# A change to a kernel

A Trainium2 kernel in raw Bass. Each change is traced through the code before it is run; then its result is given, and at the end why.

## The inputs

From the reference program:

~~~python
kernel_name = 'mk_recurrent_d2_jaxref_r4_5d888d'
~~~

The reference program's inputs, by name, type and shape:

~~~text
L0_attn_x: float32 [4, 2048, 256]
L0_attn_A_log: float32 [256, 16]
L0_attn_W_delta: float32 [256, 256]
L0_attn_b_delta: float32 [256]
L0_attn_W_B: float32 [256, 16]
L0_attn_W_C: float32 [256, 16]
L0_attn_D_skip: float32 [256]
L0_attn_norm_weight: float32 [256]
L0_ffn_Ws1: float32 [256, 128]
L0_ffn_Ws2: float32 [128, 256]
L0_ffn_W1: float32 [8, 256, 128]
L0_ffn_W2: float32 [8, 128, 256]
L0_ffn_Wr: float32 [256, 8]
L1_attn_Wq: float32 [256, 256]
L1_attn_bq: float32 [256]
L1_attn_Wk: float32 [256, 256]
L1_attn_bk: float32 [256]
L1_attn_Wv: float32 [256, 256]
L1_attn_bv: float32 [256]
L1_attn_Wp: float32 [256, 256]
L1_attn_bp: float32 [256]
L1_attn_lambda_q1: float32 [8, 1, 16]
L1_attn_lambda_k1: float32 [8, 1, 16]
L1_attn_lambda_q2: float32 [8, 1, 16]
L1_attn_lambda_k2: float32 [8, 1, 16]
L1_ffn_Wg: float32 [8, 256]
L1_ffn_W1: float32 [8, 256, 1024]
L1_ffn_W2: float32 [8, 512, 256]
~~~

## The kernel

This version passes the check below. Parts that the changes do not touch are left out, as marked.

~~~python
import numpy as np
import concourse.bass as bass
from concourse import mybir
from contextlib import ExitStack
from collections import namedtuple
F32 = mybir.dt.float32
BF16 = mybir.dt.bfloat16
F16 = mybir.dt.float16
I32 = mybir.dt.int32
U32 = mybir.dt.uint32
ALU = mybir.AluOpType
ACT = mybir.ActivationFunctionType
AX_X = mybir.AxisListType.X
P = 128
B, L, D = 4, 2048, 256
NS = 16
# ... lines 17 to 20 left out
BANK = 512
# ... lines 22 to 36 left out
PART_EXP, ROW_EXP = 13, 15
# ... lines 38 to 45 left out
        for n, after in zip(nums, nums[1:] + [None]):
# ... lines 47 to 52 left out
def turnover(nc, done, nxt, io, m):
    with ExitStack() as ctx:
# ... lines 55 to 78 left out
        relu = [m.sT[:, 0, bass.ts(n, BANK)] for n in range(4)]
        top, oh, pos, base, tmp, fidx = m.top, m.oh, m.lg, m.base, m.tmp, m.fidx
        POS_DONE = 14
        first = done is None
        with nc.Block() as block:
            @block.sync
            def _(sp):
                if first:
                    return
                x1 = io.x1[done:done + 1, :, :].rearrange("o (i p) d -> p (o i) d", p=P)
# ... lines 89 to 92 left out
                for g in range(4):
                    sp.wait_ge(s.v_out, 4 * (g + 1))
                    sp.dma_start(io.vp[:, bass.ts(g, 4), H1 * done:H1 * (done + 1), :].rearrange("p i h c -> p i (h c)"), vs[:, g % 2, :, 0:D]).then_inc(v_st[g % 2], 16)
                for n in range(16):
                    if n == 8:
                        sp.wait_ge(s.gated, 2)
                        sp.dma_start(io.places[done:done + 1, :, :, :].rearrange("o p k i -> (o p) k i"), m.gidx).then_inc(s.kept, 16)
                        sp.dma_start(io.gates[done:done + 1, :, :, :].rearrange("o p k i -> (o p) k i"), m.gate).then_inc(s.kept, 16)
                    w, k, g = n // 8, n // 4 % 2, n % 4
                    sp.wait_ge(s.q2, n + 1)
                    dst = (io.qp, io.kp)[w][done:done + 1, 8 * k:8 * k + 8, :, :, bass.ts(g, BANK)].rearrange("o h d n t -> (o h d) n t")
# ... lines 104 to 111 left out
            def _(pe):
                def turn_y(lo, hi):
                    for i in range(lo, hi):
                        if i >= 8 and i % 2 == 0:
                            pe.wait_ge(s.g, i - 6)
                        for k in range(KD):
                            mm = pe.transpose(m.bank[i // 2 % 4][:, (i % 2) * D + k * P:(i % 2) * D + (k + 1) * P], m.sT[:, k, bass.ts(i, P)], m.ident[:])
                        mm.then_inc(s.turned_y, 1)
                def turn_r():
                    for n in range(8):
# ... lines 122 to 125 left out
                        for q in range(4):
                            mm = pe.transpose(m.bank[4 + n % 4][:, bass.ts(q, P)], xr[:, 4 * g + q, bass.ts(k, P)], m.ident[:])
                        mm.then_inc(s.turned_r, 1)
                def deltas(lo, hi):
                    for j in range(lo, hi):
# ... lines 131 to 136 left out
                        for c in range(KD):
                            mm = pe.matmul(m.bank[4 + j % 4], m.wd[:, c, bass.ts(k, P)], m.xrT[:, c, bass.ts(g, BANK)],
                                           start=(c == 0), stop=(c == KD - 1))
                        mm.then_inc(s.z, 1)
                def bcs():
                    for g in range(4):
                        pe.wait_ge(s.zb, g + 5)
                        for c in range(KD):
                            mm = pe.matmul(m.bank[4 + g][0:96, :], m.wbc[:, c, :], m.xrT[:, c, bass.ts(g, BANK)],
                                           start=(c == 0), stop=(c == KD - 1))
                        mm.then_inc(s.bc, 1)
                def turn_x(lo, hi):
                    for n in range(lo, hi):
# ... lines 150 to 155 left out
                        for q in range(4):
                            mm = pe.transpose(m.bank[4 + n % 4][:, bass.ts(q, P)], x0[:, 4 * g + q, bass.ts(k, P)], m.ident[:])
                        mm.then_inc(s.turned_x, 1)
                def turn_n():
                    for n in range(8):
# ... lines 161 to 166 left out
                        for q in range(4):
                            mm = pe.transpose(m.bank[n % 4][:, bass.ts(q, P)], xn[:, 4 * g + q, bass.ts(k, P)], m.ident[:])
                        mm.then_inc(s.turned_n, 1)
                def values():
                    for i in range(TILES):
# ... lines 172 to 176 left out
                        for c in range(KD):
                            mm = pe.matmul(m.bank[i % 4][:, 0:VW], m.xnT[:, c, bass.ts(i, P)], m.wvg[:, c, :],
                                           start=(c == 0), stop=(c == KD - 1))
                        mm.then_inc(s.v, 1)
                def counts():
# ... lines 182 to 184 left out
                    pe.matmul(m.bank[0][:, 0:TILES * E1], m.before, chosen, start=True, stop=True)
                    pe.matmul(m.bank[1][:, 0:TILES * E1], m.ones, chosen, start=True, stop=True).then_inc(s.counts, 1)
                def router():
                    for i in range(TILES):
                        for c in range(KD):
                            mm = pe.matmul(m.bank[4][:, bass.ts(i, E0)], m.x0T[:, c, bass.ts(i, P)], m.wr[:, c, :],
                                           start=(c == 0), stop=(c == KD - 1))
                    mm.then_inc(s.logit, 1)
                def shared():
# ... lines 194 to 196 left out
                    for g in range(4):
                        if g == 3:
                            pe.wait_ge(s.relu, 1)
                        for c in range(KD):
                            mm = pe.matmul(m.bank[5 + g % 3], m.ws1[:, c, :], m.x0T[:, c, bass.ts(g, BANK)],
# ... lines 202 to 205 left out
                    for i in range(TILES):
# ... lines 207 to 211 left out
                        pe.matmul(m.bank[5 + i % 3][:, 0:D], relu[i // 4][:, bass.ts(i % 4, P)], m.ws2,
                                  start=True, stop=True).then_inc(s.out, 1)
                def projections(lo, hi):
                    for n in range(lo, hi):
# ... lines 216 to 222 left out
                        for c in range(KD):
                            mm = pe.matmul(m.bank[(n + 2) % 4], (m.wq, m.wk)[w][:, c, bass.ts(k, P)], m.xnT[:, c, bass.ts(g, BANK)],
                                           start=(c == 0), stop=(c == KD - 1))
                        mm.then_inc(s.proj, 1)
                def column_sums():
                    pe.wait_ge(s.squares, 2)
                    for w in range(2):
                        for c in range(KD):
                            mm = pe.matmul(m.bank[0][:, bass.ts(w, D)], m.ones, m.wsq[:, w, bass.ts(c, D)], start=(c == 0), stop=(c == KD - 1))
# ... lines 232 to 259 left out
                if nxt is not None:
                    pe.wait_ge(s.pmax, 1)
                    pe.matmul(m.bank[4][0:1, 0:1], m.pmax, m.ones[:, 0:1], start=True, stop=True).then_inc(s.count, 1)
            @block.vector
            def _(dve):
# ... lines 265 to 284 left out
                def prep_norm():
                    for i in range(TILES):
                        if not first:
                            dve.wait_ge(s.silu, i // 4 + 1)
                        dve.tensor_scalar(x0[:, i, :], xp[:, i, :], pm[:, i, 0:1], psm[:, 1, i:i + 1],
                                          ALU.subtract, ALU.mult).then_inc(s.x0, 1)
# ... lines 291 to 293 left out
                def sums(g):
# ... lines 295 to 297 left out
                    for i in range(4 * g, 4 * g + 4):
                        dve.wait_ge(s.turned_y, i // 2 * 2 + 2)
                        dve.tensor_tensor(sig[:, i, :], sig[:, i, :], m.bank[i // 2 % 4][:, (i % 2) * D:(i % 2 + 1) * D], ALU.mult).then_inc(s.g, 1)
# ... lines 301 to 311 left out
                def norm():
# ... lines 313 to 318 left out
                    for i in range(TILES):
                        dve.tensor_scalar(xn[:, i, :], m.x[:, i, :], mv[:, i, 0:1], sm[:, 1, i:i + 1],
                                          ALU.subtract, ALU.mult).then_inc(s.xn, 1)
# ... lines 322 to 331 left out
                def split_high():
                    dve.wait_ge(s.p1, 1)
                    dve.tensor_tensor(r1, bcx, m.bc3[:], ALU.subtract).then_inc(s.r1, 1)
                def split_low():
# ... lines 336 to 338 left out
                    dve.tensor_tensor(m.bc3[64:96, :], r1[64:96, :], p2[64:96, :], ALU.subtract).then_inc(s.r2, 1)
# ... lines 340 to 347 left out
                def values_out():
                    dve.wait_ge(s.stored, 32)
                    dve.wait_ge(s.xn, TILES)
                    for i in range(TILES):
# ... lines 352 to 356 left out
                        dve.tensor_tensor(vs[:, q % 2, i % 4, :], m.bank[i % 4][:, 0:VW], m.bvg, ALU.add).then_inc(s.v_out, 1)
# ... lines 358 to 374 left out
                def place_rows():
                    dve.wait_ge(s.counts, 1)
                    then(dve.tensor_copy(m.count.rearrange("p e i -> p i e"), m.bank[1][:, 0:TILES * E1].rearrange("p (i e) -> p i e", e=E1)))
# ... lines 378 to 382 left out
                    then(dve.tensor_tensor(pos, base[:, :, 0:TILES].rearrange("p e i -> p i e"),
                                           m.bank[0][:, 0:TILES * E1].rearrange("p (i e) -> p i e", e=E1), ALU.add))
                    assert n_chain[0] == POS_DONE
                    for k in range(2):
                        place, keep, slot, near = (tmp[:, 4 * k + q, :] for q in range(4))
                        then(dve.tensor_tensor(oh[:, k, :, :], oh[:, k, :, :], pos, ALU.mult))
                        then(dve.tensor_reduce(place, oh[:, k, :, :], AX_X, ALU.add))
# ... lines 390 to 397 left out
                        then(dve.tensor_tensor(m.dgate[:, k, :], top[:, :, k], top[:, :, 1 - k], ALU.subtract))
# ... lines 399 to 403 left out
                def shared_top():
                    lg = m.lg
                    dve.wait_ge(s.logit, 1)
                    dve.tensor_copy(lg[:].rearrange("p i e -> p (i e)"), m.bank[4][:, 0:TILES * E0]).then_inc(s.lgt, 1)
# ... lines 408 to 411 left out
                    dve.tensor_tensor(t[:, 0, :], m.top[:, :, 1], m.top[:, :, 0], ALU.subtract).then_inc(s.diff, 1)
                def shared_prob():
# ... lines 414 to 422 left out
                    dve.tensor_reduce(m.pmax, m.prob.rearrange("p i e -> p (i e)"), AX_X, ALU.max).then_inc(s.pmax, 1)
                def shared_out():
                    dve.wait_ge(s.turned_x, 8)
                    for i in range(TILES):
                        dve.wait_ge(s.out, i + 1)
                        dve.tensor_copy(m.nat[:, i, :], m.bank[5 + i % 3][:, 0:D]).then_inc(s.acc, 1)
                def split_projections(lo, hi):
                    for n in range(lo, hi):
                        w, k = n // 8, n // 4 % 2
                        dve.wait_ge(s.q1, n + 1)
                        dve.scalar_tensor_tensor(parts[1][:, n % QBUFS, :], m.bank[(n + 2) % 4], (m.bq, m.bk)[w][:, k:k + 1], parts[0][:, n % QBUFS, :],
                                                 ALU.add, ALU.subtract).then_inc(s.q2, 1)
                def bound_projections():
# ... lines 436 to 439 left out
                    then(dve.tensor_reduce(m.qkn[:, 2:4], m.bqk, AX_X, ALU.max))
                    dve.wait_ge(s.colsum, 1)
                    then(dve.tensor_reduce(m.qkn[:, 0:2], m.bank[0].rearrange("p (w n) -> p w n", w=2), AX_X, ALU.max))
# ... lines 443 to 504 left out
                if nxt is not None:
                    dve.wait_ge(s.count, 1)
                    dve.tensor_copy(m.taken, m.bank[4][0:1, 0:1]).then_inc(s.flag, 1)
            @block.scalar
            def _(act):
# ... lines 510 to 518 left out
                def prep_rms():
                    for i in range(TILES):
                        act.wait_ge(s.prr, 1)
                        act.wait_ge(s.x0, i + 1)
                        act.activation(xr[:, i, :], x0[:, i, :], ACT.Identity, scale=psm[:, 5, i:i + 1]).then_inc(s.xr, 1)
                def evac_r():
                    for n in range(8):
                        g, k = n // KD, n % KD
                        act.wait_ge(s.turned_r, n + 1)
                        act.activation(m.xrT[:, k, bass.ts(g, BANK)], m.bank[4 + n % 4], ACT.Identity, scale=m.nw[:, k:k + 1]).then_inc(s.ev_r, 1)
                def biased(lo, hi):
                    for j in range(lo, hi):
                        k, g = j // 4, j % 4
                        act.wait_ge(s.z, j + 1)
                        act.activation(m.lnd[:, k, bass.ts(g, BANK)], m.bank[4 + j % 4], ACT.Identity, bias=m.bd[:, k:k + 1]).then_inc(s.zb, 1)
# ... lines 534 to 536 left out
                def bc_out():
                    if not first:
                        act.wait_ge(s.turned_y, TILES)
                    for g in range(4):
                        act.wait_ge(s.bc, g + 1)
                        act.copy(bcx[:, bass.ts(g, BANK)], m.bank[4 + g][0:96, :]).then_inc(s.bcx, 1)
# ... lines 543 to 545 left out
                def evac_x(lo, hi):
                    for n in range(lo, hi):
# ... lines 548 to 551 left out
                        act.copy(m.x0T[:, k, bass.ts(g, BANK)], m.bank[4 + n % 4]).then_inc(s.ev_x, 1)
                def evac_n():
                    for n in range(8):
                        g, k = n // KD, n % KD
                        act.wait_ge(s.turned_n, n + 1)
                        act.copy(m.xnT[:, k, bass.ts(g, BANK)], m.bank[n % 4]).then_inc(s.ev_n, 1)
                def soft():
                    for k in range(KD):
                        act.wait_ge(s.t_abs, k + 1)
                        act.activation(t1[:, k, :], t1[:, k, :], ACT.Exp, scale=-1.0).then_inc(s.t_exp, 1)
# ... lines 562 to 564 left out
                def tanhs():
                    for k in range(KD):
                        act.wait_ge(s.sp, k + 1)
                        act.activation(m.lnd[:, k, :], m.lnd[:, k, :], ACT.Tanh, scale=1.0 / HALFSPAN, bias=m.eps[:, 2:3]).then_inc(s.th, 1)
# ... lines 569 to 575 left out
                def roots_out():
                    for k in range(KD):
# ... lines 578 to 580 left out
                        act.activation(t1[:, k, :], m.lnd[:, k, :], ACT.Exp, scale=0.5).then_inc(s.sq, 1)
# ... lines 582 to 584 left out
                def hidden():
                    act.wait_ge(s.r1, 1)
                    for g in range(4):
                        act.wait_ge(s.hid, g + 1)
                        act.activation(relu[g], m.bank[5 + g % 3], ACT.Relu).then_inc(s.relu, 1)
# ... lines 590 to 595 left out
                def split_projections(lo, hi):
                    if lo == 0 and nxt is not None:
                        act.wait_ge(s.r2, 2)
                    for n in range(lo, hi):
# ... lines 600 to 603 left out
                        act.activation(parts[0][:, n % QBUFS, :], m.bank[(n + 2) % 4], ACT.Identity, bias=(m.bq, m.bk)[w][:, k:k + 1]).then_inc(s.q1, 1)
# ... lines 605 to 651 left out
            def _(pool):
# ... lines 653 to 669 left out
                pool.wait_ge(io.scattered, (done + 1) * 16 * 2 * TILES)
        s.clear()
UNITS = 2 * KD * NS
def scan_batch(nc, b, io, m):
    with ExitStack() as ctx:
# ... lines 675 to 680 left out
        LO, HI = slice(0, SPLIT), slice(SPLIT, HALF)
        def unit(i):
            half, k, n = i // (KD * NS), i // NS % KD, i % NS
            return half * HALF, k, n
        with nc.Block() as block:
            @block.sync
            def _(sp):
                def load(dst, at):
                    sp.dma_start(dst, io.x[at:at + 1, :, :].rearrange("o (i p) d -> p (o i) d", p=P)).then_inc(s.x_in, 16)
# ... lines 690 to 699 left out
            def _(pe):
                def spread(dst, row, t0):
                    for q in range(2):
                        mm = pe.matmul(dst[:, q, :], m.sel[:, bass.ts(row, P)], m.bc3[:, t0 + BANK * q:t0 + BANK * (q + 1)],
# ... lines 704 to 717 left out
                def skip(i, q):
                    t0, k, n = unit(i)
                    pe.matmul(y[:, q, :], m.dskip[:, k, :], m.xrT[:, k, t0 + BANK * q:t0 + BANK * (q + 1)],
# ... lines 721 to 725 left out
                for i in range(UNITS):
# ... lines 727 to 733 left out
                    for q in range(2):
                        mm = pe.matmul(y[:, q, :], m.ident[:], hc[i % 2][:, bass.ts(q, BANK)],
                                       start=(i % NS == 0), stop=True, skip_group_check=True)
                    mm.then_inc(s.y_added, 1)
                    if i % NS in SKIP_AT:
                        skip(i, SKIP_AT.index(i % NS))
            @block.scalar
            def _(act):
# ... lines 742 to 746 left out
                def inverse(i):
# ... lines 748 to 750 left out
                    act.activation(inv[i % 2], m.lnd[:, k, t0:t0 + HALF], ACT.Sigmoid, scale=-1.0,
                                   bias=m.ainv[:, k, n:n + 1]).then_inc(s.inv, 1)
                def decay(i):
# ... lines 754 to 756 left out
                    act.activation(flat(pdec), m.lnd[:, k, t0:t0 + HALF], ACT.Tanh, scale=-0.5,
# ... lines 758 to 828 left out
def routed_expert(nc, e, m):
    with ExitStack() as ctx:
        s = stage_sems(nc, ctx, "routed", "hid relu sq out acc")
        relu = [m.work[:, bass.ts(n, BANK)] for n in range(4)]
        sq = [m.work[:, bass.ts(n, BANK)] for n in range(4, 8)]
        with nc.Block() as block:
            @block.tensor
            def _(pe):
                for g in range(4):
                    for c in range(KD):
                        mm = pe.matmul(m.bank[g][:, :], m.w1[:, c, :], m.x0T[:, c, bass.ts(g, BANK)],
                                       start=(c == 0), stop=(c == KD - 1))
                    mm.then_inc(s.hid, 1)
                for i in range(TILES):
# ... lines 843 to 845 left out
                    pe.matmul(m.bank[4 + i % 4][:, 0:D], sq[i // 4][:, bass.ts(i % 4, P)], m.w2[:],
                              start=True, stop=True).then_inc(s.out, 1)
            @block.scalar
            def _(act):
                for g in range(4):
                    act.wait_ge(s.hid, g + 1)
                    act.activation(relu[g], m.bank[g][:, :], ACT.Relu).then_inc(s.relu, 1)
# ... lines 853 to 855 left out
            def _(dve):
                for i in range(TILES):
                    dve.wait_ge(s.out, i + 1)
                    dve.scalar_tensor_tensor(m.nat[:, i, :], m.bank[4 + i % 4][:, 0:D], m.prob[:, i, bass.ds(e, 1)],
# ... lines 860 to 871 left out
def build_first_layer(nc, io):
    with ExitStack() as ctx:
# ... lines 874 to 903 left out
        sb("before", [P, P]); sb("eid", [P, E1]); sb("count", [P, E1, TILES])
# ... lines 905 to 916 left out
        with ExitStack() as c2:
            with nc.Block() as block:
                @block.scalar
                def _(act):
                    for g in range(4):
                        act.dma_start(x_first[:, bass.ts(g, 4), :], io.x[0:1, bass.ts(g, BANK), :].rearrange("o (i p) d -> p (o i) d", p=P)).then_inc(x_in[g], 16)
# ... lines 923 to 959 left out
                        dve.tensor_scalar(m.dskip[:, k, :], m.ident[:], m.ds[:, k:k + 1], None, ALU.mult)
                    dve.tensor_scalar(m.ainv[:], m.alog[:], -1.0, LN2, ALU.mult, ALU.add)
                    dve.tensor_scalar(m.adec[:], m.alog[:], -0.5, LN2 / 2, ALU.mult, ALU.add)
        s.clear()
        ps = ctx.enter_context(nc.psum_tensor("l0_ps", [P, 8, BANK], F32))
        t["bank"] = [ps[:, i, :] for i in range(8)]
        t["pair"] = [ps[:, 2 * i:2 * i + 2, :] for i in range(4)]
        m = named(**t)
        turnover(nc, None, 0, io, m)
        for b in range(B):
            taken = nc.values_load(m.taken, min_val=0, max_val=P)
            with nc.If(taken > 0):
                with nc.Fori(0, E0) as e:
                    load_expert(nc, io.W1[bass.ts(e, 1), :, :].rearrange("o d f -> (o d) f"),
                                io.W2[bass.ts(e, 1), :, :].rearrange("o f d -> (o f) d"), m)
                    routed_expert(nc, e, m)
            scan_batch(nc, b, io, m)
            turnover(nc, b, b + 1 if b + 1 < B else None, io, m)
LAMBDA_INIT = 0.8
HEADS = B * H1
STACK = 3 * HD
QB, QG = 1024, 256
KT = L // P
# ... lines 983 to 997 stand in the diff
        def part(src, n):
            return src[bass.ds(h, 1), :, n, :].rearrange("o d t -> (o d) t")
        both = src_q[bass.ds(h, 1), :, :, :].rearrange("o d n t -> n (o d) t")
        for r in range(2):
            row = 64 * r
            sp.dma_start(m.qs[row:row + 2 * HD, buf, :], both).then_inc(a.loaded, 16)
            sp.dma_start(m.qs[row + 2 * HD:row + STACK, buf, :], part(src_q, 0)).then_inc(a.loaded, 16)
            for at, n in ((0, 0), (HD, 0), (2 * HD, 1)):
                sp.dma_start(m.ks[row + at:row + at + HD, buf, :], part(src_k, n)[:, bass.ts(r, HALF)]).then_inc(a.loaded, 16)
    def load_v(h, buf):
        sp.dma_start(m.vst[:, buf, :, 0:HD], io.vp[:, :, bass.ds(h, 1), :].rearrange("p i o c -> p i (o c)")).then_inc(a.v_loaded, 16)
    def rows(step, half, buf):
        sp.wait_ge(a.mlo, step + 1)
# ... lines 1011 to 1017 stand in the diff
        s = stage_sems(nc, ctx, "exp", "squares norms limits scales scales_step whi wlo turned xhi xlo hid gelu prod hhi hlo out y split spread ones ident_in lam_in late_in lam_prod lam_sum lam_low lam_ex lam_diff lam_mean")
        xl, st = (io.xg0, io.xg1), (io.yg0, io.yg1)
        FIRST, TURN, HID, Y = m.pair[0], m.bank[2], m.bank[3:6], m.bank[6:8]
        RT, MT = ROWS // P, I1 // P
        PEAK_AT, HIGH_AT, LOW_AT = 4, 11, 12
        PREPARE, DIVIDE = 2, 3
        W1, W2 = slice(0, WIDE1), slice(WIDE1, WIDE1 + WIDE2)
        AFTER_ALL = PEAK_AT + 16
        P1, P2, R1, A1, A2, IA, HB, IY = 2, 3, 4, 6, 7, 8, 9, 10
        def peaks(n):
            return 2 * (n - PEAK_AT) if PEAK_AT <= n < AFTER_ALL else None
        def peaks_before(n):
            return 2 * (min(max(n, PEAK_AT), AFTER_ALL) - PEAK_AT)
        def factor(e, at):
            return m.factors[:, e % 2, at:at + 1]
        def hid_bank(n, mt, half):
            return HID[(2 * MT * n + 2 * mt + half) % 3]
        with nc.Block() as block:
            @block.sync
            def _(sp):
                load, load_v, rows = attention_loads(sp, io, m, a)
                def next_weights(e):
                    sp.wait_ge(s.wlo, 2 * e)
                    load_weights(sp, io, m, e)
                load_rows(sp, io, m, 0)
                sp.dma_start(m.ident, io.ident).then_inc(s.ident_in, 16)
                load_weights(sp, io, m, 0)
                load_rows(sp, io, m, 1)
                next_weights(1)
                sp.wait_ge(s.split, 5)
                for r in range(2):
                    sp.dma_start(m.bp3[:, r, :], m.bpart).then_inc(s.spread, 16)
                sp.wait_ge(a.init, 5)
                load(0, 0)
                sp.wait_ge(a.loaded, LOAD)
                load(1, 1)
                load_v(0, 0)
                next_weights(2)
                next_weights(3)
                rows(0, 0, 0)
                for e in range(4, E1):
# ... lines 1059 to 1065 stand in the diff
                def rows_out(n):
                    pool.wait_ge(s.y, n + 1)
                    pool.dma_start(io.yd[bass.ts(n, ROWS), :].rearrange("(p r) d -> p r d", p=P), m.yout[:, n % 2, :, :]).then_inc(st[n % 2], 16)
                pool.memset(m.E[:, 3, :, :], 1.0).then_inc(a.init, 1)
                pool.wait_ge(a.init, 1)
                pool.memset(m.vst, 0.0).then_inc(a.init, 1)
                pool.wait_ge(a.init, 2)
                pool.memset(m.vst[:, :, :, HD:HD + 1], 1.0).then_inc(a.init, 1)
                pool.wait_ge(a.init, 3)
                pool.memset(m.ks[32:64, :, :], 2.0 ** ROW_EXP).then_inc(a.init, 1)
                pool.wait_ge(a.init, 4)
                pool.memset(m.ks[96:128, :, :], 2.0 ** ROW_EXP).then_inc(a.init, 1)
                pool.wait_ge(a.init, 5)
                for n in range(BLOCKS):
                    if n + 2 < BLOCKS:
                        pool.wait_ge(s.turned, KD * (n + 1))
                        load_rows(pool, io, m, n + 2)
                    if n:
                        rows_out(n - 1)
                rows_out(BLOCKS - 1)
                for j in range(2):
                    pool.wait_ge(st[j], 16 * (BLOCKS // 2))
            @block.tensor
            def _(pe):
                def norms(e, n):
# ... lines 1091 to 1097 left out
                    for c in range(2 * KD):
                        pe.matmul(FIRST[:, 0, :], m.ones, m.wsq[:, bass.ts(c, BANK)], start=(c == 0), stop=(c == 2 * KD - 1))
# ... lines 1100 to 1112 left out
                def hidden(n, mt):
                    w, x = n // PER % 2, n % 2
                    for half in range(2):
                        i = MT * n + mt
                        if half == 0 and i >= 2:
                            pe.wait_ge(s.prod, i - 1)
                        if half == 1 and i >= 1:
                            pe.wait_ge(s.gelu, i)
                        for k in range(KD):
                            col = 2 * I1 * k + I1 * half + P * mt
                            for wpart, xpart in ((0, 0), (0, 1), (1, 0)):
                                mm = pe.matmul(hid_bank(n, mt, half), m.wparts[:, w, wpart, col:col + P], m.xt[:, x, xpart, k, :],
# ... lines 1125 to 1138 left out
                def peak(job):
# ... lines 1140 to 1145 left out
                    for r in range(2):
                        row = slice(64 * r, 64 * r + STACK)
                        mm = pe.matmul(FIRST[:, r, :], peak_queries(m, row, 0, i), m.ks[row, 0, bass.ts(kh, BANK)], start=True, stop=True)
# ... lines 1149 to 1153 left out
                for n in range(BLOCKS):
# ... lines 1155 to 1158 left out
                    first = peaks(n)
# ... lines 1160 to 1178 left out
            def _(act):
# ... lines 1180 to 1182 left out
                def weights_high(e):
# ... lines 1184 to 1186 left out
                    for part, at in ((W1, A1), (W2, A2)):
                        act.activation(m.wparts[:, e % 2, 0, part], m.wst[:, part], ACT.Copy, scale=factor(e, at)).then_inc(s.whi, 1)
                def rows_high(n, k):
# ... lines 1190 to 1192 left out
                    act.activation(m.xt[:, n % 2, 0, k, :], TURN, ACT.Copy, scale=2.0 ** X_EXP).then_inc(s.xhi, 1)
                def gelu(n, mt):
# ... lines 1195 to 1198 left out
                    act.activation(m.g[:, mt % 2, :], hid_bank(n, mt, 0), ACT.Gelu, scale=factor(n // PER, IA)).then_inc(s.gelu, 1)
# ... lines 1200 to 1212 left out
                for n in range(BLOCKS):
# ... lines 1214 to 1230 left out
                    if n == HIGH_AT:
                        act.wait_ge(a.mfin, 1)
                        act.activation(m.mrow[:, 0, :], m.mx[:], ACT.Copy, scale=-(2.0 ** -ROW_EXP)).then_inc(a.mhi, 1)
            @block.vector
            def _(dve):
                def scales(e):
                    f = m.factors[:, e % 2, :]
                    bits = lambda ap: ap.bitcast(I32)
                    done = [12 * e]
                    def then(ins):
                        done[0] += 1
                        ins.then_inc(s.scales_step, 1)
                        dve.wait_ge(s.scales_step, done[0])
                    dve.wait_ge(s.norms, e + 1)
                    then(dve.tensor_reduce(f[:, 0:1], FIRST[:, 0, :], AX_X, ALU.max))
                    then(dve.tensor_reduce(f[:, 1:2], FIRST[:, 1, 0:D], AX_X, ALU.max))
# ... lines 1247 to 1258 left out
                def weights_low(e):
                    for k, (part, at) in enumerate(((W1, A1), (W2, A2))):
                        dve.wait_ge(s.whi, 2 * e + k + 1)
                        dve.scalar_tensor_tensor(m.wparts[:, e % 2, 1, part], m.wst[:, part], factor(e, at), m.wparts[:, e % 2, 0, part],
                                                 ALU.mult, ALU.subtract).then_inc(s.wlo, 1)
                def rows_low(n, k):
                    dve.wait_ge(s.xhi, KD * n + k + 1)
                    dve.scalar_tensor_tensor(m.xt[:, n % 2, 1, k, :], TURN, 2.0 ** X_EXP, m.xt[:, n % 2, 0, k, :], ALU.mult, ALU.subtract).then_inc(s.xlo, 1)
# ... lines 1267 to 1273 left out
                def hidden_low(n, mt):
                    dve.wait_ge(s.hhi, MT * n + mt + 1)
                    dve.tensor_tensor(m.ht[:, n % 2, 1, mt, :], m.h[:, mt % 2, :], m.ht[:, n % 2, 0, mt, :], ALU.subtract).then_inc(s.hlo, 1)
# ... lines 1277 to 1281 left out
                def first_peak(job):
                    dve.wait_ge(a.ring, job + 1)
                    dve.tensor_reduce(m.mpart[:, job // 16, job % 16:job % 16 + 1], FIRST.rearrange("p a b -> p (a b)"), AX_X, ALU.max).then_inc(a.ring_free, 1)
                    if job == 15:
                        dve.wait_ge(a.ring_free, job + 1)
                        dve.tensor_reduce(m.mx[:], m.mpart[:, 0, :].rearrange("p (i c) -> p i c", c=2), AX_X, ALU.max).then_inc(a.mfin, 1)
                def first_low_row(n):
                    if n == LOW_AT:
                        dve.wait_ge(a.mhi, 1)
                        dve.scalar_tensor_tensor(m.mrow[:, 1, :], m.mx[:], -(2.0 ** -ROW_EXP), m.mrow[:, 0, :], ALU.mult, ALU.subtract).then_inc(a.mlo, 1)
                def mix_sums():
# ... lines 1293 to 1296 left out
                    for n in range(2):
                        dve.tensor_reduce(m.lsum[:, n, :], m.lam[:, 2 * n, :].rearrange("p (h d) -> p h d", d=HD), AX_X, ALU.add).then_inc(s.lam_sum, 1)
                    dve.wait_ge(s.lam_sum, 2)
                    dve.tensor_scalar(m.lsum[:, 2:4, :], m.lsum[:, 0:2, :], 5.0, None, ALU.min).then_inc(s.lam_low, 1)
                def mix_mean():
                    dve.wait_ge(s.lam_ex, 1)
                    dve.tensor_tensor(m.lsum[:, 0, :], m.lsum[:, 4, :], m.lsum[:, 5, :], ALU.subtract).then_inc(s.lam_diff, 1)
# ... lines 1304 to 1306 left out
                    dve.tensor_reduce(m.lm[:, 0:1], m.lsum[:, 1, :], AX_X, ALU.add).then_inc(s.lam_mean, 1)
                    dve.wait_ge(s.lam_mean, 1)
                    dve.tensor_scalar(m.nlam, m.lm[:, 0:1], -1.0 / 8, None, ALU.mult).then_inc(s.lam_mean, 1)
                def bias_parts():
# ... lines 1311 to 1313 left out
                    dve.tensor_tensor(m.brest[:, 0, :], m.brow, m.bpart[:, 0, :], ALU.subtract).then_inc(s.split, 1)
# ... lines 1315 to 1317 left out
                    dve.tensor_tensor(m.brest[:, 1, :], m.brest[:, 0, :], m.bpart[:, 1, :], ALU.subtract).then_inc(s.split, 1)
# ... lines 1319 to 1326 left out
                for n in range(BLOCKS):
                    first = peaks(n)
# ... lines 1329 to 1354 left out
def combine_experts(pool, io, m, s, load_sums, load_piece, divide):
    PACE = 7
    LOAD_BEHIND, DIVIDE_BEHIND = (4, 9, 13), (5, 10, 14)
    PARTS = TILES // FT
    moved = [0]
    def store_piece(done, i):
        b, part = done // PARTS, done % PARTS
        pool.dma_start(io.f[b:b + 1, :, part, i * D:(i + 1) * D].rearrange("o p n -> (o p) n"), m.fsum[:, i, :]).then_inc(m.moved, 16)
        moved[0] += 16
    pool.memset(m.units, 1.0).then_inc(m.gate_ready, 1)
    pool.wait_ge(m.gate_ready, 1)
    for b in range(B):
        pool.dma_start(m.gidx, io.places[b:b + 1, :, :, :].rearrange("o p k i -> (o p) k i")).then_inc(m.looked_up, 16)
        pool.dma_start(m.gate_in, io.gates[b:b + 1, :, :, :].rearrange("o p k i -> (o p) k i")).then_inc(m.looked_up, 16)
        pool.wait_ge(m.looked_up, 32 * (b + 1))
        pool.tensor_tensor(m.gate, m.gate_in, m.units, ALU.mult).then_inc(m.gate_ready, 1)
        for part in range(PARTS):
            done = PARTS * b + part
            for i in range(FT):
                for k in range(2):
                    n = 2 * i + k
                    pool.wait_ge(s.mfin, PACE * done + n * PACE // (2 * FT) + 1)
                    place = m.gidx[:, k, FT * part + i:FT * part + i + 1]
                    pool.indirect_dma_start(m.y[:, k, i, :], None, io.yd, bass.IndirectOffsetOnAxis(ap=place, axis=0),
                                            bounds_check=SLOTS - 1, oob_is_err=False).then_inc(m.moved, 16)
                    moved[0] += 16
                    if done and n % 2 == 0:
                        store_piece(done - 1, i)
                    if done - 1 in LOAD_BEHIND:
                        load_piece(LOAD_BEHIND.index(done - 1), n)
            pool.wait_ge(m.gate_ready, b + 2)
            pool.wait_ge(m.moved, moved[0])
            gates = m.gate[:, :, bass.ts(part, FT)].unsqueeze(3).to_broadcast([P, 2, FT, D])
            pool.tensor_tensor(m.y, m.y, gates, ALU.mult).then_inc(m.gated, 1)
            pool.wait_ge(m.gated, done + 1)
            pool.tensor_tensor(m.fsum, m.y[:, 0, :, :], m.y[:, 1, :, :], ALU.add).then_inc(m.summed, 1)
            pool.wait_ge(m.summed, done + 1)
            if done in LOAD_BEHIND:
                load_sums(LOAD_BEHIND.index(done))
            if done in DIVIDE_BEHIND:
                divide(DIVIDE_BEHIND.index(done))
    for i in range(FT):
        store_piece(PARTS * B - 1, i)
# ... lines 1398 to 1408 stand in the diff
    def drained(t, l):
        return CHUNKS * t + l + 1 + EX0
    with nc.Block() as block:
        @block.sync
        def _(sp):
            def store(t, slot, half, par):
                sp.wait_ge(s.o_copy, t + 1)
                for g in range(4):
                    sp.dma_start(io.ot[bass.ds(slot, 1), :, half * QB + QG * g:half * QB + QG * (g + 1)].rearrange("o c t -> (o c) t"),
                                 m.osb[32 * g:32 * g + HD + 1, par, :]).then_inc(o_st[par], 16)
            load, load_v, rows = attention_loads(sp, io, m, s)
            with sp.Fori(0, HEADS // 4) as g:
                for j in range(4):
                    h = 4 * g + j
                    sp.wait_ge(s.loaded, LOAD * (h + 2))
                    sp.wait_ge(s.score, PAIRS * (2 * h) + 1)
                    load((h + 2) % HEADS, (j + 2) % 4)
                    sp.wait_ge(s.v_loaded, 16 * (h + 1))
                    sp.wait_ge(s.av, SLOTS_A * (2 * h) + 1 + AV0)
                    sp.sem_inc(s.v_free, 1)
                    load_v((h + 1) % HEADS, (j + 1) % 2)
                    rows(2 * h + 1, 1, j)
                    store(2 * h, h, 1, 0)
                    rows(2 * h + 2, 0, (j + 1) % 4)
                    store(2 * h + 1, h + 1, 0, 1)
            store(2 * HEADS, HEADS, 1, 0)
            sp.wait_ge(s.loaded, LOAD * (HEADS + 2))
            sp.wait_ge(s.v_loaded, 16 * (HEADS + 1))
            sp.wait_ge(s.mrow, ROW * (2 * HEADS + 1))
            sp.wait_ge(o_st[0], 64 * (HEADS + 1) + OS0)
            sp.wait_ge(o_st[1], 64 * HEADS + OS0)
        @block.gpsimd
        def _(pool):
            def load_sums(b):
                h0, stored = b * H1 + 1, H1 * (b + 1)
                pool.wait_ge(o_st[0], 64 * (stored + 1) + OS0)
                pool.wait_ge(o_st[1], 64 * stored + OS0)
                if b:
                    pool.wait_ge(m.rec_out, 16 * b)
                pool.dma_start(m.sums, io.ot[h0:h0 + H1, HD, :].rearrange("h (a t) -> h a t", t=QG)).then_inc(m.sums_in, 16)
            def load_piece(b, n):
                h0, k, cols = b * H1 + 1, n // 4, bass.ts(n % 4, BANK)
                pool.dma_start(m.nT[:, b, k, cols], io.ot[h0 + 8 * k:h0 + 8 * k + 8, 0:HD, cols].rearrange("h c t -> h c t")).then_inc(m.n_in, 16)
            def divide(b):
                pool.wait_ge(m.recip, b + 1)
                pool.dma_start(io.rec[b:b + 1, :, :].rearrange("o h (a t) -> (o h a) t", t=QG), m.sums).then_inc(m.rec_out, 16)
                pool.wait_ge(m.rec_out, 16 * (b + 1))
                for q in range(4):
                    for k in range(KD):
                        pool.dma_start(m.rec[:, k, :], io.rec[b, 8 * k:8 * k + 8, bass.ts(q, BANK)].unsqueeze(1).to_broadcast([8, HD, BANK])).then_inc(m.n_in, 16)
                    done = 4 * b + q + 1
                    pool.wait_ge(m.n_in, 128 * (b + 1) + 32 * done)
                    part = m.nT[:, b, :, bass.ts(q, BANK)]
                    pool.tensor_tensor(part, part, m.rec, ALU.mult).then_inc(m.divided, 1)
                    pool.wait_ge(m.divided, done)
                    pool.tensor_tensor(m.rec[:, 0, :], part[:, 1, :], m.nlam.to_broadcast([P, BANK]), ALU.mult).then_inc(m.scaled, 1)
                    pool.wait_ge(m.scaled, done)
                    pool.tensor_tensor(part[:, 0, :], part[:, 0, :], m.rec[:, 0, :], ALU.add).then_inc(m.mixed, 1)
                    pool.wait_ge(m.mixed, done)
            combine_experts(pool, io, m, s, load_sums, load_piece, divide)
            pool.dma_start(m.f0, io.f[0:1, :, :, :].rearrange("o p g (i d) -> (o p) (g i) d", d=D)).then_inc(m.early, 16)
            pool.dma_start(m.x10, io.x1[0:1, :, :].rearrange("o (i p) d -> p (o i) d", p=P)).then_inc(m.early, 16)
            pool.wait_ge(m.early, 32)
        @block.tensor
        def _(pe):
            def peak(i, kh, buf, n, wait):
                pe.wait_ge(s.ring_free, wait)
                for r in range(2):
                    row = slice(64 * r, 64 * r + STACK)
                    mm = pe.matmul(ring[n % 2][:, r, :], peak_queries(m, row, buf, i), m.ks[row, buf, bass.ts(kh, BANK)], start=True, stop=True)
                mm.then_inc(s.ring, 1)
            def scores(sl, hf, t, j, half):
                l = 4 * sl + 2 * hf
                pe.wait_ge(s.ex, drained(t, l - 2))
                for r in range(2):
                    row = slice(64 * r, 64 * r + STACK + 2)
                    mm = pe.matmul(score_bank(t, l + r), m.ks[row, j, bass.ts(sl, P)], m.qs[row, j, half * QB + hf * BANK:half * QB + (hf + 1) * BANK],
                                   start=True, stop=True)
                mm.then_inc(s.score, 1)
            def values(sl, kk, par):
                for q in range(4):
                    mm = pe.matmul(O[32 * q:32 * q + 32, :], m.vst[:, par, SLOTS_A * kk + sl, :], m.E[:, sl % 4, kk, bass.ts(q, QG)],
# ... lines 1491 to 1493 left out
            for q in range(4):
                pe.matmul(O[32 * q:32 * q + 32, :], m.vst[:, 1, q, :], m.E[:, 3, 0, bass.ts(q, QG)],
                          start=True, stop=True, skip_group_check=True)
            def step(h, t, j, half):
                u, local = 2 * j + half, 0
# ... lines 1499 to 1501 left out
                pe.wait_ge(s.mrow, ROW * (t + 1))
                if half == 0:
                    pe.wait_ge(s.loaded, LOAD * (h + 2))
                    pe.wait_ge(s.v_loaded, 16 * (h + 1))
                for sl in range(SLOTS_A):
                    for hf in range(2):
                        peak(8 * half + sl, hf, nxt, PRO + local, w())
                        local += 1
                        scores(sl, hf, t, j, half)
# ... lines 1511 to 1513 left out
                            pe.wait_ge(s.ex, drained(t - 1, 4 * (SLOTS_A - 1) + 2 + hf))
                        if sl == 1 and hf == 0:
                            pe.wait_ge(s.o_copy, t + 1)
                        values((sl - 1) % SLOTS_A, hf, (j if half or sl else j + 1) % 2)
                assert local == NRING
            for h in range(HEADS):
                for half in range(2):
                    step(h, 2 * h + half, h % 4, half)
            t = 2 * HEADS
            for kk in range(2):
                pe.wait_ge(s.ex, drained(t - 1, 4 * (SLOTS_A - 1) + 2 + kk))
                values(SLOTS_A - 1, kk, (HEADS - 1) % 2)
        @block.scalar
        def _(act):
            scale = act.alloc_register("score_scale")
            act.reg_load(scale, io.score_scale[0:1, 0:1].bitcast(I32))
            act.sem_inc(s.ex, EX0)
            act.sem_inc(o_st[0], OS0)
            act.sem_inc(o_st[1], OS0)
            def copy_out(t, par, stored):
                act.wait_ge(s.av, SLOTS_A * t + 1 + AV0)
                act.wait_ge(o_st[par], 64 * stored + OS0)
                act.copy(m.osb[:, par, :], O).then_inc(s.o_copy, 1)
# ... lines 1537 to 1543 stand in the diff
                    for hf in range(2):
                        act.wait_ge(s.score, PAIRS * t + 2 * sl + hf + 1)
                        for kk in range(2):
                            if (sl, hf, kk) == COPY_AT:
                                copy_out(t, par, pairs)
                            act.activation(m.E[:, sl % 4, kk, bass.ts(hf, BANK)], score_bank(t, 4 * sl + 2 * hf + kk), ACT.Exp, scale=scale).then_inc(s.ex, 1)
                    if sl == HIGH_AT:
                        high_row(t)
            for t in range(2 * HEADS):
                step(t, t % 2, t // 2)
            copy_out(2 * HEADS, 0, HEADS)
        @block.vector
        def _(dve):
            dve.sem_inc(s.ring_free, RF0)
            dve.sem_inc(s.av, AV0)
            def peak(job, half, n, ready):
                dve.wait_ge(s.ring, ready)
# ... lines 1561 to 1570 stand in the diff
                for sl in range(SLOTS_A):
                    for kh in range(2):
                        peak(2 * sl + kh, half, PRO + local, PRO + NRING * t + local + 1)
                        if local == 0:
                            dve.wait_ge(s.mlo, t + 1)
                            last(1 - half, PRO + NRING * t)
                        local += 1
                    if sl == LOW_AT:
                        low_row(t)
            def invert(b):
                dve.wait_ge(m.sums_in, 16 * (b + 1))
                dve.reciprocal(m.sums, m.sums).then_inc(m.recip, 1)
            turns = [0] + [H1 * (b + 1) + 4 for b in range(B - 1)] + [HEADS]
            for b in range(B):
                with dve.Fori(turns[b], turns[b + 1]) as h:
                    for half in range(2):
                        step(h, 2 * h + half, half)
                if b < B - 1:
                    invert(b)
    s.clear()
def output_batches(nc, io, m):
    with ExitStack() as ctx:
        s = stage_sems(nc, ctx, "output", "in1 in2 in3 o_in h_in sums_in recip rec_out rec_in spread divided mix out sig silu prod sum st0 st1 st2 st3")
        loaded, st = (None, s.in1, s.in2, s.in3), (s.st0, s.st1, s.st2, s.st3)
        PARTS = TILES // FT
        JOBS = B * PARTS
        F = [m.f0, m.f12[:, 0, :, :], m.f12[:, 1, :, :]]
        X = [m.x10, m.x12[:, 0, :, :], m.x12[:, 1, :, :]]
# ... lines 1599 to 1607 left out
        with nc.Block() as block:
# ... lines 1609 to 1631 left out
            def _(pe):
                def spread(g):
# ... lines 1634 to 1637 left out
                    for k in range(KD):
                        mm = pe.matmul(rec_pair(g)[:, k, :], m.heads[:, k, :], m.rec3[:, bass.ts(g, BANK)], start=True, stop=True)
# ... lines 1640 to 1660 left out
            def _(dve):
                def heads():
                    dve.wait_ge(s.o_in, 32)
                    for g in range(PARTS):
                        part = m.n3[:, :, bass.ts(g, BANK)]
# ... lines 1666 to 1683 left out
            def _(act):
                act.dma_start(m.sums3, io.ot[h0:h0 + H1, HD, :].rearrange("h (a t) -> h a t", t=QG)).then_inc(s.sums_in, 16)
                for j in range(JOBS):
                    b, four = rows(j)
                    if j == 2:
                        act.wait_ge(s.recip, 1)
                        act.dma_start(io.rec[LAST:B, :, :].rearrange("o h (a t) -> (o h a) t", t=QG), m.sums3).then_inc(s.rec_out, 16)
# ... lines 1691 to 1705 left out
def build_second_layer(nc, io):
    with ExitStack() as ctx:
# ... lines 1708 to 1710 left out
        ps = ctx.enter_context(nc.psum_tensor("at_ps", [P, 8, BANK], F32))
        t["bank"] = [ps[:, i, :] for i in range(8)]
# ... lines 1713 to 1716 left out
        NT, ROW = KD * L, TILES * D
        sb("late", [P, (B - 1) * NT + 2 * ROW])
# ... lines 1719 to 1725 left out
        with ExitStack() as c2:
            sb("E", [P, 4, 2, QB], F32, c2)
            sb("qs", [P, 4, L], F16, c2); sb("ks", [P, 4, HALF], F16, c2)
            sb("vst", [P, 2, KT, 32], F32, c2)
            sb("osb", [P, 2, QG], F32, c2)
            sb("mpart", [P, 2, 16], F32, c2); sb("mx", [P, 8], F32, c2);
            sb("mrow", [P, 2, 8], F16, c2)
            sb("y", [P, 2, FT, D], F32, c2); sb("fsum", [P, FT, D], F32, c2); sb("gidx", [P, 2, TILES], U32, c2); sb("gate", [P, 2, TILES], F32, c2)
            sb("gate_in", [P, 2, TILES], F32, c2); sb("rec", [P, KD, BANK], F32, c2); sb("sums", [P, QG], F32, c2); sb("units", [P, 2, TILES], F32, c2)
# ... lines 1735 to 1752 left out
        with ExitStack() as c2:
            sb("n3", [P, KD, L], F32, c2); sb("rec3", [H1, L], F32, c2); sb("sums3", [P, QG], F32, c2); sb("heads", [H1, KD, P], F32, c2)
# ... lines 1755 to 1758 left out
def build(nc, io):
    with ExitStack() as ctx:
        kept = {n: ctx.enter_context(nc.semaphore(n)) for n in ("scattered", "x_first0", "x_first1", "wg0", "xg0", "xg1", "yg0", "yg1")}
        score_scale = ctx.enter_context(nc.sbuf_tensor("score_scale", [P, 1], F32))[:]
# ... lines 1763 to 1817 left out
~~~

## The check

Each version is built for the chip and then run in the instruction-level simulator with its race detector on. The run must end, and the outputs must be finite and agree with the reference within bounds. A version can fail by a data race, a semaphore race, a deadlock, NaN or inf, wrong values, a read of memory that it has not written, or a refusal by the build. The simulator fills memory that was never written with NaN and refuses most reads of bytes that still belong to an earlier tile.

## Change 1, to the kernel above

~~~diff
--- before.py
+++ after.py
@@ -983,15 +983,15 @@
 FT = 4
 EX0, AV0, RF0, OS0 = 3, 3, 2, 64
 LOAD = 16 * 10
-ROW = 64 * 1
+ROW = 16 * 8
 ATT_SEMS = "init loaded v_loaded v_free score ex av o_copy o_st0 o_st1 ring ring_free mfin mhi mlo mrow"
 def load_rows(eng, io, m, n):
     eng.dma_start(m.xin[:, n % 2, :, :], io.xd[bass.ts(n, ROWS), :].rearrange("(p r) d -> p r d", p=P)).then_inc((io.x_first0, io.x_first1, io.xg0, io.xg1)[n if n < 2 else 2 + n % 2], 16)
 def load_weights(eng, io, m, e):
     eng.dma_start(m.wst, io.eW[bass.ts(e, P), :]).then_inc(io.wg0, 16)
 def peak_queries(m, row, buf, i):
-    half = slice(i // 8 * QB, (i // 8 + 1) * QB)
-    return m.qs[row, buf, half].rearrange("r (p i) -> r i p", i=8)[:, i % 8, :]
+    quarter = bass.ts(i // 4, BANK)
+    return m.qs[row, buf, quarter].rearrange("r (p i) -> r i p", i=4)[:, i % 4, :]
 def attention_loads(sp, io, m, a):
     src_q, src_k = io.qp.rearrange("b h d n t -> (b h) d n t"), io.kp.rearrange("b h d n t -> (b h) d n t")
     def load(h, buf):
@@ -1011,7 +1011,8 @@
         for row in (0, 64):
             for r in range(2):
                 at = row + STACK + r
-                sp.dma_start(m.qs[at:at + 1, buf, half * QB:(half + 1) * QB], m.mrow[:, r, :]).then_inc(a.mrow, 16)
+                for c in range(2):
+                    sp.dma_start(m.qs[at:at + 1, buf, bass.ts(2 * half + c, BANK)], m.mrow[:, r, bass.ts(c, 4)]).then_inc(a.mrow, 16)
     return load, load_v, rows
 def run_experts(nc, io, m, a):
     with ExitStack() as ctx:
@@ -1059,7 +1060,7 @@
                     next_weights(e)
                 sp.wait_ge(a.loaded, 2 * LOAD)
                 sp.wait_ge(a.v_loaded, 16)
-                sp.wait_ge(a.mrow, 64)
+                sp.wait_ge(a.mrow, ROW)
                 sp.wait_ge(s.spread, 32)
             @block.gpsimd
             def _(pool):
@@ -1398,11 +1399,12 @@
     pool.wait_ge(m.moved, moved[0])
 def attend(nc, io, m, s):
     ring, S, O = [m.pair[0], m.pair[1]], [m.bank[4], m.bank[5], m.bank[6]], m.bank[7][:, 0:QG]
+    peaks = m.bank[7][:, QG:QG + 8]
     o_st = (s.o_st0, s.o_st1)
     SLOTS_A, PAIRS = KT // 2, KT
     NRING = 2 * SLOTS_A
     PRO = 4 * SLOTS_A
-    HIGH_AT, LOW_AT, COPY_AT = 1, 3, (0, 1, 1)
+    HIGH_AT, LOW_AT, COPY_AT = 1, 2, (0, 1, 1)
     CHUNKS = 4 * SLOTS_A
     def score_bank(t, l):
         return S[(CHUNKS * t + l) % 3]
@@ -1537,7 +1539,7 @@
             def high_row(t):
                 act.wait_ge(s.mfin, t + 2)
                 act.wait_ge(s.mrow, ROW * (t + 1))
-                act.activation(m.mrow[:, 0, :], m.mx[:], ACT.Copy, scale=-(2.0 ** -ROW_EXP)).then_inc(s.mhi, 1)
+                act.activation(m.mrow[:, 0, :], peaks, ACT.Copy, scale=-(2.0 ** -ROW_EXP)).then_inc(s.mhi, 1)
             def step(t, par, pairs):
                 for sl in range(SLOTS_A):
                     act.wait_ge(s.av, SLOTS_A * t + sl - 2 + AV0)
@@ -1561,10 +1563,10 @@
                 dve.tensor_reduce(m.mpart[:, half, job:job + 1], ring[n % 2].rearrange("p a b -> p (a b)"), AX_X, ALU.max).then_inc(s.ring_free, 1)
             def last(half, ready):
                 dve.wait_ge(s.ring_free, ready + RF0)
-                dve.tensor_reduce(m.mx[:], m.mpart[:, half, :].rearrange("p (i c) -> p i c", c=2), AX_X, ALU.max).then_inc(s.mfin, 1)
+                dve.tensor_reduce(peaks, m.mpart[:, half, :].rearrange("p (i c) -> p i c", c=2), AX_X, ALU.max).then_inc(s.mfin, 1)
             def low_row(t):
                 dve.wait_ge(s.mhi, t + 2)
-                dve.scalar_tensor_tensor(m.mrow[:, 1, :], m.mx[:], -(2.0 ** -ROW_EXP), m.mrow[:, 0, :], ALU.mult, ALU.subtract).then_inc(s.mlo, 1)
+                dve.scalar_tensor_tensor(m.mrow[:, 1, :], peaks, -(2.0 ** -ROW_EXP), m.mrow[:, 0, :], ALU.mult, ALU.subtract).then_inc(s.mlo, 1)
             def step(h, t, half):
                 local = 0
                 dve.wait_ge(s.mfin, t + 1)
~~~

### Trace

1. The diff, hunk by hunk.
   - `ROW` goes from 64 to 128.
   - `peak_queries` takes the 128 queries of group i from a 512-column quarter with step 4, instead of a 1024-column half with step 8.
   - `rows` issues two DMAs per (row, r), each from `m.mrow[:, r, bass.ts(c, 4)]` into quarter `2 * half + c` of `m.qs`.
   - The sync wait in `run_experts` becomes `ROW`.
   - `attend` gains `peaks = m.bank[7][:, QG:QG + 8]`, and `LOW_AT` goes from 3 to 2.
   - `high_row`, `last` and `low_row` use `peaks` in place of the SBUF tile `m.mx`.

2. Does the new count of `a.mrow` agree everywhere? Rows 0 and 64, r in 0..1 and c in 0..1 give 8 DMAs of 16, so 128 = `ROW`. The waits are `ROW` in `run_experts`, `ROW * (t + 1)` in `step` and `high_row`, and `ROW * (2 * HEADS + 1)` at the end. No wait keeps the old 64. The count is consistent.

3. Can increments of two row stores mix below a threshold? `rows(1)` waits `a.mlo` for 2. That increment comes from `low_row(0)`, which waits `mhi` 2, and `high_row(0)` waits `mrow` for `ROW * 1`. All eight DMAs of step 0 have therefore landed before step 1's begin. The same chain holds for a middle t = 60 and for the last, t = 127. It also keeps `m.mrow` from being rewritten while a store reads it.

4. Do the new columns match their maxima? Take half = 0, sl = 5: i = 5, `quarter = bass.ts(1, BANK)`, so columns 512 + 4p + 1. The maximum sits in column 5 of the eight, because `mpart` column `2 * sl + kh` reduces in pairs. The store takes c = 1, columns 4..7, into quarter 1, and element (p, 1) lands at 512 + 4p + 1. With half = 1, sl = 7: i = 15, quarter 3, offset 3; store `2 * 1 + 1 = 3`, offset 3. With sl = 0, half = 0: quarter 0, offset 0 on both sides. Each destination holds 512 elements and each source 128 x 4. The relabelling is coherent. The job-to-i mapping of the experts' `peak` is among the left out lines.

5. Does `LOW_AT = 2` make a cycle? DVE reaches `low_row(t)` after six peaks of the step and waits `mhi` t + 2. ACT gives that after slot 1, needing scores up to `16 * t + 4`, the `av` and `o_st` counts, `mfin` t + 2 and `mrow` `ROW * (t + 1)`. PE issues those scores after local peaks 0..3, whose buffers DVE has released already. `mfin` t + 2 was given by `last` at local 0, and `mrow` for t was stored after the earlier `low_row(t - 1)`. Nothing on that path waits for `mlo` t + 2. The earlier place can only release `rows` sooner, and no cycle shows.

6. Is `peaks` written before its first read in `attend`? The experts still fill `m.mx` and raise `mfin` to 1. At t = 0 DVE passes `mfin` 1, does peak 0, waits `mlo` 1, then `last(1, ...)` writes `peaks` and raises `mfin` to 2. `high_row(0)` waits `mfin` for 2, and `low_row(0)` waits `mhi` for 2. The reads of `peaks` follow the write, and the next `last` waits `mlo` t + 1. As bytes, `peaks` is ordered among its own users.

7. Are the operands legal? The skill's PSUM page lets VectorE and ScalarE read PSUM and write 4-byte dtypes. The bank tile is fp32 at column 256, and `scalar_tensor_tensor` has one tensor input from PSUM, `mrow` being SBUF. PE's `start` matmuls into `O` may clear the bank's written bits, but that page says they clear bits and not data. The values in columns 256..263 would survive.

8. Who else touches bank 7? `O` is `m.bank[7][:, 0:QG]`, columns 0..255 of the same 2 KiB bank: 256 * 4 = 1024 bytes, with `peaks` at bytes 1024..1055. PE's `values` writes `O[32 * q:32 * q + 32, :]` for q 0..3, so all four quadrants. ACT's `copy_out` reads all of `O`. Before the change DVE never touched this bank. The Trainium skill's PSUM page requires engines to be kept apart by bank and quadrant, with disjoint columns still colliding. The question is whether semaphores do that.

9. DVE's write against PE, at a middle step t. DVE's `last` follows `dve.wait_ge(s.ring, ready)` for local 0, `mlo` t + 1 and its own `ring_free`. PE, having issued peak (0, 0) that raises `ring`, goes on to `scores(0, 0)`, waits `s.ex` at `drained(t - 1, 30)`, and runs `values(7, 0)` into bank 7. That wait concerns only ACT's exponentials of the previous step. No PE wait names `mfin`, and no DVE wait in `step` names `av`. The left out lines around 1499 and 1511 define `w()` and one branch; the printed `w()` use feeds `ring_free`, which `last` does not raise. For the printed waits, `values(7, 0)` or `(7, 1)` and `last` have no order.

10. ACT's read against PE. `high_row(t)` runs on ACT right after the exponentials of slot 1. Those raise `ex`, on which PE's `values(1, 0)` at sl = 2 depends, so that same increment releases PE to write bank 7 while ACT reads `peaks`. PE waits for neither `mhi` nor any later ACT increment there. `low_row(t)` on DVE, after `mhi`, likewise runs beside `values(1, ...)` or `values(2, ...)`.

11. DVE against ACT. `copy_out(t)` at `COPY_AT = (0, 1, 1)` waits `av` and `o_st`, and reads bank 7 while DVE's `last(t)` may write it. Neither waits for the other. That is a third unordered pair.

12. Could a byte-level view excuse this? Columns 0..255 and 256..263 do not overlap, so plain overlap would show nothing. The check however counts bank conflicts as races, and the passing code guards whole banks: `sums` waits `s.turned_y` for `i // 2 * 2 + 2`, both tiles of the bank, before reading one.

13. Weighing: counts, layout, first writes and operand rules hold, and no deadlock shows. What remains is bank 7, shared without order by PE's `values`, DVE's `last` and `low_row`, and ACT's `high_row`, recurring in every step from t = 0. The forecast is a PSUM bank conflict reported as a data race; the remaining doubt is whether the detector looks at banks or only bytes.

Verdict before the run: it fails with a data race (chance of passing: 14 in 100).

### Result

The version failed with a data race.

~~~text
PsumBankConflict: PSUM bank conflict (core 0): DVE WRITE(at_ps) and the earlier PE WRITE(at_ps) both use PSUM bank 7, partitions 0-31, and nothing orders them: the earlier instruction is PE instruction #6969 and engine DVE is only synchronized with PE instructions through #6966.
Prior Instruction I-26191 :  PE Matmult wait:S[att_ex]>=2 out=[dt.float32@at_ps_set+3584:[[4096, 32], [1, 256]]] in=[dt.float32@at_E_set+6144:[[8192, 128], [1, 256]], dt.float32@at_vst_set+736:[[1024, 128], [1, 32]]] start_tensor_calc=False stop_tensor_calc=False tile_size=(128, 32) tile_position=(0, 0) 
Current Instruction I-57072 : DVE TensorReduce wait:S[att_ring_free]>=R[DVE_tmp_57069] out=[dt.float32@at_ps_set+3840:[[4096, 128], [1, 8]]] in=[dt.float32@at_mpart_set+16:[[32, 128], [2, 8], [1, 2]]] op=AluOpType.max axis=AxisListType.X  update:S[att_mfin]++1
~~~

## Trying a fix

Step 9 found this: I-26191 is `values(7, 0)` at t = 0 (`att_ex` >= 2, at_ps 3584), I-57072 is `last(1, ...)` writing 3840, both bank 7. Banks 0-6 hold `ring` and `S`, so `peaks` needs storage outside PSUM; extra waits would tie it to `values`.

~~~diff
--- before.py
+++ after.py
@@ -1400,5 +1400,5 @@
 def attend(nc, io, m, s):
     ring, S, O = [m.pair[0], m.pair[1]], [m.bank[4], m.bank[5], m.bank[6]], m.bank[7][:, 0:QG]
-    peaks = m.bank[7][:, QG:QG + 8]
+    peaks = m.mx[:]
     o_st = (s.o_st0, s.o_st1)
     SLOTS_A, PAIRS = KT // 2, KT
~~~

With `peaks` on the existing SBUF tile `m.mx`, DVE leaves bank 7 and `high_row` no longer reads it, which closes steps 9 to 11 together. `mfin`, `mhi` and `mlo` still order all users of the tile, and no space is added. The quarter layout, `ROW` of 128 and `LOW_AT` of 2 stay; their counts and waits held in the trace. The remaining risk is a fault in these that the conflict hid in later steps. Chance of passing: 93 in 100.

The patched version passed the check.

The pass confirms that bank 7 was the fault and that the quarter layout, `ROW` of 128 and `LOW_AT` of 2 hold beside it, though none was tested alone; the patched version was not run on a chip. It cures the fault without an added wait and gives up only the move of the maxima into PSUM. That banks 0 to 3 hold `ring` is likely: the second layer's `pair` is left out. No other printed place needs mending.

## Why change 1 failed

The deciding rule, given by the message and the Trainium skill's PSUM page, is that two engines must be ordered per bank and 32-partition quadrant, disjoint columns included. Before the change the maxima lay in the SBUF tile `m.mx`, which kept DVE out of bank 7 in `attend`. On a chip an overlap would raise `PSUM_COLLISION` and can lose writes; whether these two coincide there was not run.

The trace in hindsight. Step 9 decided it, with no order between `values(7, 0)` and `last`. It worked at a middle t, while the report is from t = 0, where the wait on `s.ex` is met by `EX0` alone.

Step 8 is false in "Before the change DVE never touched this bank": `routed_expert` has DVE read `m.bank[4 + i % 4]`, bank 7 at i = 3. Within `attend`, which the step is about, it holds.

The result bears out step 12 and settles the doubt left in step 13: for two engines in PSUM the checker goes by bank and quadrant, not bytes. The pairs of steps 10 and 11 were not reported; the patched version has neither, since `peaks` now names an SBUF tile. Steps 4 and 9 noted left-out lines, and the fault did not turn on them. The patched version keeps the new `ROW`, the quarters and `LOW_AT = 2` and passes, which agrees with steps 2 to 5.

To carry over. When a scratch tile moves from SBUF into spare columns of a PSUM bank, list every engine that uses that bank and find a semaphore ordering each pair per bank and quadrant, since disjoint columns do not help.
